# A change to a kernel

A Trainium2 kernel in Tile. Each change is traced through the code before it is run; then its result is given, and at the end why.

## The inputs

From the reference program:

~~~python
kernel_name = 'mk_sandwich_d4_jaxref_r8_0198a7'
~~~

The reference program's inputs, by name, type and shape:

~~~text
L0_attn_x: float32 [8, 256, 128]
L0_attn_w_q: float32 [128, 1024]
L0_attn_w_k: float32 [128, 1024]
L0_attn_w_v: float32 [128, 2048]
L0_attn_w_a: float32 [128, 16]
L0_attn_w_b: float32 [128, 16]
L0_attn_w_g: float32 [128, 2048]
L0_attn_w_out: float32 [2048, 128]
L0_attn_A_log: float32 [16]
L0_attn_dt_bias: float32 [16]
L0_attn_conv_q: float32 [1024, 4]
L0_attn_conv_k: float32 [1024, 4]
L0_attn_conv_v: float32 [2048, 4]
L0_attn_norm_w: float32 [128]
L0_ffn_wqkv: float32 [2, 128, 1536]
L0_ffn_q_scale: float32 [2, 64]
L0_ffn_k_scale: float32 [2, 64]
L0_ffn_wo: float32 [2, 512, 128]
L0_ffn_ln_g: float32 [2, 128]
L0_ffn_ln_b: float32 [2, 128]
L0_ffn_w1: float32 [2, 128, 682]
L0_ffn_b1: float32 [2, 682]
L0_ffn_w2: float32 [2, 341, 128]
L0_ffn_b2: float32 [2, 128]
L1_attn_W1_q: float32 [64, 256]
L1_attn_W2_q: float32 [64, 256]
L1_attn_W1_k: float32 [64, 128]
L1_attn_W2_k: float32 [64, 128]
L1_attn_Wv: float32 [128, 128]
L1_attn_bv: float32 [128]
L1_attn_Wo: float32 [128, 128]
L1_attn_bo: float32 [128]
L1_ffn_w1_w: float32 [512, 128]
L1_ffn_w1_s: float32 [512]
L1_ffn_w2_w: float32 [512, 128]
L1_ffn_w2_s: float32 [512]
L1_ffn_h1_w: float32 [512, 512]
L1_ffn_h1_s: float32 [512]
L1_ffn_h2_w: float32 [512, 512]
L1_ffn_h2_s: float32 [512]
L1_ffn_w3_w: float32 [128, 512]
L1_ffn_w3_s: float32 [128]
L2_attn_Wq: float32 [128, 1024]
L2_attn_Wk: float32 [128, 1024]
L2_attn_Wv: float32 [128, 1024]
L2_attn_Wo: float32 [1024, 128]
L2_ffn_gate_W: float32 [128, 8]
L2_ffn_gate_b: float32 [8]
L2_ffn_expert_W: float32 [8, 128, 128]
L2_ffn_expert_b: float32 [8, 128]
L3_attn_ln1_w: float32 [128]
L3_attn_ln1_b: float32 [128]
L3_attn_ln2_w: float32 [128]
L3_attn_ln2_b: float32 [128]
L3_attn_m1_W_in: float32 [512, 128]
L3_attn_m1_conv_w: float32 [256, 4]
L3_attn_m1_conv_b: float32 [256]
L3_attn_m1_W_xp: float32 [136, 256]
L3_attn_m1_W_dt: float32 [256, 8]
L3_attn_m1_dt_b: float32 [256]
L3_attn_m1_A_log: float32 [256, 64]
L3_attn_m1_D: float32 [256]
L3_attn_m1_W_out: float32 [128, 256]
L3_attn_m2_W_in: float32 [512, 128]
L3_attn_m2_conv_w: float32 [256, 4]
L3_attn_m2_conv_b: float32 [256]
L3_attn_m2_W_xp: float32 [136, 256]
L3_attn_m2_W_dt: float32 [256, 8]
L3_attn_m2_dt_b: float32 [256]
L3_attn_m2_A_log: float32 [256, 64]
L3_attn_m2_D: float32 [256]
L3_attn_m2_W_out: float32 [128, 256]
L3_ffn_w_gate: int32 [384, 128]
L3_ffn_w_up: int32 [384, 128]
L3_ffn_w_down: int32 [128, 384]
~~~

## The kernel

This version passes the check below. Parts that the changes do not touch are left out, as marked.

~~~python
from contextlib import ExitStack
import numpy as np
import concourse.bass as bass
import concourse.tile as tile
from concourse import mybir
F32 = mybir.dt.float32
BF16 = mybir.dt.bfloat16
I32 = mybir.dt.int32
AF = mybir.ActivationFunctionType
ALU = mybir.AluOpType
AX = mybir.AxisListType
PSUM = bass.MemoryType.PSUM
P = 128
NB = 8
L = 256
NT = NB * L // P
D = 128
EPS = 1e-5
NEG = -1e30
LEVELS = (1, 2, 4, 8, 16, 32)
LOG1P = (
    1.0, -0.49999892711639404, 0.33329710364341736, -0.24951615929603577,
# ... lines 23 to 27 left out
    row, col = i[:, None], i[None, :]
# ... lines 29 to 119 left out
class Ctx:
    def __init__(self, tc, I, es):
        self.tc, self.nc, self.I = tc, tc.nc, I
        self.const = es.enter_context(tc.tile_pool(name="const", bufs=1))
        self.small = es.enter_context(tc.tile_pool(name="small", bufs=4))
        self.turn = 0
    def load(self, name, shape, pool=None, ap=None, dtype=F32, bcast=False, eng=None):
        pool = pool or self.const
        t = pool.tile(shape, dtype, name="w_" + name)
        ap = self.I[name] if ap is None else ap
        if bcast:
            ap = ap.partition_broadcast(P)
        (eng or self.nc.sync).dma_start(out=t, in_=ap)
        return t
    def evac(self, out, in_, eng=None):
        if eng is None:
            self.turn ^= 1
            eng = "sv"[self.turn]
        if eng == "s":
            self.nc.scalar.copy(out, in_)
        else:
            self.nc.vector.tensor_copy(out, in_)
    def rsqrt(self, out, in_, bias, scale=1.0):
        self.nc.scalar.activation(out, in_, AF.Sqrt, bias=bias, scale=scale)
        self.nc.vector.reciprocal(out, out)
    def layernorm(self, dst, src, n):
        nc = self.nc
        st = self.small.tile([P, n, 6], F32, name="ln_st")
        mv = self.small.tile([P, n, 2], F32, name="ln_mv")
        rs = self.small.tile([P, n], F32, name="ln_rs")
        for i in range(n):
            nc.vector.bn_stats(out=st[:, i, :], in_=src[:, i, :])
            nc.vector.bn_aggr(out=mv[:, i, :], in_=st[:, i, :])
        self.rsqrt(rs, mv[:, :, 1], self.eps)
        for i in range(n):
            nc.vector.tensor_scalar(dst[:, i, :], src[:, i, :], mv[:, i, 0:1], rs[:, i:i + 1], ALU.subtract, ALU.mult)
    def add_normed(self, pool, y, i0, n):
        t = pool.tile([P, n, D], F32, name="yn")
        self.layernorm(t, y, n)
        xs = self.x[:, i0:i0 + n, :]
        self.nc.gpsimd.tensor_tensor(xs, xs, t, ALU.add)
    def normed_T(self, pool, psum, dst, off, keep=None, tag="a", xtag=None):
        nc = self.nc
        if off:
            nc.gpsimd.memset(dst[:, :, 0:off], 0.0)
        for g in range(NT // 4):
            xn = keep[:, 4 * g:4 * g + 4, :] if keep is not None else pool.tile([P, 4, D], F32, name="xn", tag=xtag or "xn")
            self.layernorm(xn, self.x[:, 4 * g:4 * g + 4, :], 4)
            self.transposed(psum, dst[:, 2 * g:2 * g + 2, off:off + L], xn, tag)
    def transposed(self, psum, dst, src, tag="a"):
        ps = psum.tile([P, 512], F32, name="ps_t", tag=tag)
        for j in range(4):
            self.nc.tensor.transpose(ps[:, j * P:(j + 1) * P], src[:, j, :], self.ident)
        self.evac(dst, ps.rearrange("p (b t) -> p b t", t=L))
    def softplus(self, pool, out, z, n, name):
        nc = self.nc
        u = pool.tile([P, n], F32, name=name + "_u")
        acc = pool.tile([P, n], F32, name=name + "_acc")
        nc.scalar.activation(u, z, AF.Abs)
        nc.scalar.activation(u, u, AF.Exp, scale=-1.0)
        nc.vector.tensor_scalar(acc, u, LOG1P[-1], None, ALU.mult)
        for c in LOG1P[-2::-1]:
            nc.vector.scalar_tensor_tensor(acc, acc, c, u, ALU.add, ALU.mult)
        nc.vector.scalar_tensor_tensor(out, z, 0.0, acc, ALU.max, ALU.add)
def over(ap, n, axis):
    a = ap.unsqueeze(axis)
    s = list(a.shape)
    s[axis] = n
    return a.to_broadcast(s)
def l0_attn(k):
    nc, I, x = k.nc, k.I, k.x
    R2, H4, C2 = range(2), range(4), range(2)
    HALF = (slice(0, 64), slice(64, 128))
    with ExitStack() as es:
        w = es.enter_context(k.tc.tile_pool(name="l0a_w", bufs=1))
        raw = es.enter_context(k.tc.tile_pool(name="l0a_raw", bufs=1))
        s1 = es.enter_context(k.tc.tile_pool(name="l0a_s1", bufs=1))
        s2 = es.enter_context(k.tc.tile_pool(name="l0a_s2", bufs=2))
        s3 = es.enter_context(k.tc.tile_pool(name="l0a_s3", bufs=3))
        psum = es.enter_context(k.tc.tile_pool(name="l0a_ps", bufs=2, space=PSUM))
        psum2 = es.enter_context(k.tc.tile_pool(name="l0a_ps2", bufs=3, space=PSUM))
        def pa():
            return psum.tile([P, 512], F32, name="ps_a", tag="a")
        def pb():
            return psum2.tile([P, 2, 512], F32, name="ps_b", tag="b")
        after = k.load("c_after", [P, P], w)
        causal, ident16 = w.tile([P, P], BF16, name="causal"), w.tile([P, P], BF16, name="ident16")
# ... lines 207 to 209 left out
        levels, ident64 = k.load("c_levels", [P, len(LEVELS), 64], w), k.load("c_ident64", [P, 64], w)
# ... lines 211 to 214 left out
        wk = [w.tile([P, 4, 2048], F32, name=f"wk{h}", tag="wk") for h in range(2)]
        wg = [w.tile([P, 1024], F32, name=f"wg{h}", tag="wg") for h in range(2)]
        wo = [w.tile([P, 8, D], F32, name=f"wo{h}", tag="wo") for h in range(2)]
        def weights(h):
            for j in range(4):
                sl = slice(j * 512, (j + 1) * 512)
                wr = raw.tile([P, 512], F32, name="wr")
                nc.sync.dma_start(out=wr, in_=I["l0a_w"][h, :, sl])
                for tap in range(4):
                    cv = raw.tile([P, 512], F32, name="cv", bufs=2)
                    nc.scalar.dma_start(out=cv, in_=I["l0a_conv"][h, tap, sl].partition_broadcast(P))
                    nc.vector.tensor_tensor(wk[h][:, tap, sl], wr, cv, ALU.mult)
            nc.sync.dma_start(out=wg[h], in_=I["l0a_wg"][:, h * 1024:(h + 1) * 1024])
            nc.sync.dma_start(out=wo[h], in_=I["l0a_wout"][8 * h:8 * h + 8].rearrange("h p d -> p h d"))
            nc.vector.tensor_scalar(wo[h], wo[h], norm_w, None, ALU.mult)
        xT = s1.tile([P, NB, 3 + L], F32, name="xT")
        k.normed_T(s2, psum, xT, 3, xtag="gU")
        weights(0)
        def gates(name):
            return s1.tile([P, NT, 16], F32, name=name)
        beta, g, eG, eGd = gates("beta"), gates("g"), gates("eG"), gates("eGd")
        ps = pa()
# ... lines 237 to 243 left out
        flat = "p i h -> p (i h)"
# ... lines 245 to 248 left out
        ps = pa()
# ... lines 250 to 256 left out
        ysb = s1.tile([P, NT, D], F32, name="ysb")
        Yfs = []
        for j in C2:
            t = s1.tile([P, 8, P], F32, name=f"Yf{j}")
            nc.gpsimd.memset(t[64:128, :, 0:64], 0.0)
            Yfs.append(t)
        def slots(ap):
            return ap.rearrange("p (r s) -> p s r", r=2)
        def pairs(ap):
            return ap.rearrange("p (s r) -> p s r", r=2)
        def prepare(h2, b, c, o):
            i, h0 = 2 * b + c, 8 * h2
            qk = s2.tile([P, 2, 8, 64], F32, name="qk")
            v = s3.tile([P, 8, P], F32, name="v")
# ... lines 271 to 280 left out
            var = s1.tile([P, 5, 8, 64], F32, name="var")
            sq = var[:, 0:2].rearrange("p a h d -> p (a h d)")
            nc.gpsimd.tensor_tensor(sq, qkf, qkf, ALU.mult)
            rr = s2.tile([P, 2, 8], F32, name="rr")
            nc.vector.tensor_reduce(rr, var[:, 0:2], AX.X, ALU.add)
            k.rsqrt(rr, rr, k.eps6)
            cf = s2.tile([P, 5, 8], F32, name="cf")
# ... lines 288 to 300 left out
            if c == 0:
                o["kd"] = s2.tile([P, 8, 64], F32, name="kd")
# ... lines 303 to 305 left out
            T = s2.tile([P, 4, 3, P], F32, name="T")
            todo = [(T[:, p, n, :], n, p) for n in range(3) for p in H4]
            dsts = [T[:, :, n, :] for n in range(3)]
            if c:
                o["T2"] = T2 = s1.tile([P, 4, 2, P], F32, name="T2")
# ... lines 311 to 316 left out
            E = s1.tile([P, 8, P], F32, name="E")
            pe = pb()
            for r in R2:
                gh = g[:, i, h0 + 4 * r:h0 + 4 * r + 4]
                gU = s2.tile([P, 4, P], F32, name="gU")
# ... lines 322 to 340 left out
            o["M"] = M = s2.tile([P, 8, P], F32, name="M")
            o["Q"] = Q = s2.tile([P, 8, P], F32, name="Q")
# ... lines 343 to 346 left out
        def blocks(ps, at, lhs, rhs):
            for first in R2:
                for p in H4:
                    for hf in R2:
                        r = first ^ hf
                        nc.tensor.matmul(
                            ps[HALF[hf], r, at + p * 64:at + (p + 1) * 64], lhs[HALF[hf], 4 * r + p, :], rhs(HALF[hf], 4 * r + p),
                            start=True, stop=True,
                        )
        def inverses(os, Yf):
            XY, Z = {}, {}
            for n in range(len(LEVELS)):
                last = n == len(LEVELS) - 1
                for c in C2:
                    Ps = s2.tile([P, 8, 64], F32, name="Ps")
                    nc.gpsimd.tensor_tensor(Ps, os[c]["M"][:, :, 0:64], over(levels[:, n, :], 8, 1), ALU.mult)
                    ps = pb()
                    if n == 0:
                        t = XY[c] = s3.tile([P, 2, 8, 64], F32, name="XY")
# ... lines 366 to 368 left out
                    else:
                        X = XY[c][:, 0]
                        blocks(ps, 0, Ps, lambda rows, h: X[rows, h, :])
                        Z[c] = s2.tile([P, 8, 64], F32, name="Z")
# ... lines 373 to 375 left out
                for c in C2:
                    X, Y = XY[c][:, 0], XY[c][:, 1]
# ... lines 378 to 392 left out
            for c in C2:
# ... lines 394 to 396 left out
                Z[c] = s2.tile([P, 8, 64], F32, name="Z")
# ... lines 398 to 403 left out
        def outputs(h2, b, c, o, Yf, S):
# ... lines 405 to 407 left out
            if c:
                ps = pb()
                for p in H4:
                    for r in R2:
                        nc.tensor.matmul(ps[:, r, p * P:(p + 1) * P], o["T2"][HALF[r], p, 1, :], S[HALF[r], p, :], start=True, stop=True)
                nc.vector.tensor_tensor(v, ps.rearrange(heads, t=P), v, ALU.add)
            ps = pb()
            for h in range(8):
                nc.tensor.matmul(ps[:, h // 4, (h % 4) * P:(h % 4 + 1) * P], Yf[:, h, :], v[:, h, :], start=True, stop=True)
            dl = s2.tile([P, 8, P], F32, name="dl")
            nc.scalar.copy(dl.rearrange("p h t -> p (h t)"), ps.rearrange("p r c -> p (r c)"))
            if c == 0:
                ps = pa()
                for p in H4:
                    for r in R2:
                        nc.tensor.matmul(ps[HALF[r], p * P:(p + 1) * P], o["kd"][:, 2 * p + r, :], dl[:, 4 * r + p, :], start=True, stop=True)
                k.evac(S.rearrange("p h t -> p (h t)"), ps)
            po = pb()
            for h in range(8):
                r, p = divmod(h, 4)
                nc.tensor.matmul(po[:, r, p * P:(p + 1) * P], Q[:, h, :], dl[:, h, :], start=True, stop=c == 0)
                if c:
                    nc.tensor.matmul(po[:, r, p * P:(p + 1) * P], o["T2"][HALF[r], p, 0, :], S[HALF[r], p, :], start=False, stop=True)
            pg = pb()
            for r in R2:
                nc.tensor.matmul(pg[:, r, :], xT[:, b, 3 + c * P:3 + (c + 1) * P], wg[h2][:, r * 512:(r + 1) * 512], start=True, stop=True)
            gate = s2.tile([P, 8, P], F32, name="gate")
            nc.scalar.activation(gate.rearrange("p h t -> p (h t)"), pg.rearrange("p r c -> p (r c)"), AF.Silu)
            osq = s1.tile([P, 8, P], F32, name="osq", tag="E")
            nc.scalar.activation(osq.rearrange("p h t -> p (h t)"), po.rearrange("p r c -> p (r c)"), AF.Square)
            rs = s2.tile([P, 8], F32, name="rs")
# ... lines 439 to 443 left out
            yT = s2.tile([P, 8, P], F32, name="yT", tag="dl")
            for r in R2:
                ps = pa()
                for p in H4:
                    nc.tensor.transpose(ps[:, p * P:(p + 1) * P], gate[:, 4 * r + p, :], k.ident)
                k.evac(yT[:, 4 * r:4 * r + 4, :].rearrange("p h t -> p (h t)"), ps)
            ps = pa()
            for h in range(8):
                nc.tensor.matmul(ps[:, 0:D], yT[:, h, :], wo[h2][:, h, :], start=h == 0, stop=h == 7)
            if h2 == 0:
                k.evac(ysb[:, i, :], ps[:, 0:D])
            else:
                nc.vector.tensor_tensor(ysb[:, i, :], ps[:, 0:D], ysb[:, i, :], ALU.add)
        for h2 in range(2):
            if h2:
                weights(1)
            for b in range(NB):
                os = [{}, {}]
                S = s2.tile([P, 4, P], F32, name="S")
# ... lines 463 to 469 left out
def load_l0_ffn(k, pool):
# ... lines 471 to 476 left out
    for l in range(2):
        w = {}
        for n, shape in (("wqkv", [P, 1536]), ("wo", [P, 4, D]), ("w1", [P, 768]), ("w2", [P, 3, D])):
            w[n] = pool.tile(shape, F32, name=f"w_l0f_{n}{l}")
            k.nc.sync.dma_start(out=w[n], in_=k.I["l0f_" + n][l])
        w["qs"] = pool.tile([P, 2, 64], F32, name=f"w_l0f_qs{l}")
        k.nc.scalar.dma_start(out=w["qs"], in_=k.I["l0f_qs"][l].partition_broadcast(P))
        k.l0f.append(w)
def l0_ffn(k):
    nc, I = k.nc, k.I
    with ExitStack() as es:
        s1 = es.enter_context(k.tc.tile_pool(name="l0f_s1", bufs=1))
        s2 = es.enter_context(k.tc.tile_pool(name="l0f_s2", bufs=2))
        psum = es.enter_context(k.tc.tile_pool(name="l0f_ps", bufs=4, space=PSUM))
        psum2 = es.enter_context(k.tc.tile_pool(name="l0f_ps2", bufs=2, space=PSUM))
        def pa():
            return psum.tile([P, 512], F32, name="ps_a", tag="a")
        def pb():
            return psum2.tile([P, 1024], F32, name="ps_b", tag="b")
        y = s1.tile([P, NT, D], F32, name="y")
        for gq in range(4):
            k.layernorm(y[:, 4 * gq:4 * gq + 4], k.x[:, 4 * gq:4 * gq + 4], 4)
        hT = s1.tile([P, NB, L + 1], F32, name="hT")
        nc.gpsimd.memset(hT[64:128, :, 0:1], 0.0)
        tabs = []
        for l in range(2):
            tb, qs = s1.tile([P, 2, 2, 2, 64], F32, name=f"tab{l}"), k.l0f[l]["qs"]
# ... lines 504 to 507 left out
        def attention(l, b):
            w, tb = k.l0f[l], tabs[l]
            V = s2.tile([P, 2, 512], F32, name="V")
            T = s2.tile([P, 2, 4, 2, P], F32, name="T", tag="T")
            for c in range(2):
                lhsT = hT[:, b, c * P:(c + 1) * P]
                qk = s2.tile([P, 2, 8, 64], F32, name="qk")
                for j in range(3):
                    ps = pa()
                    nc.tensor.matmul(ps, lhsT, w["wqkv"][:, j * 512:(j + 1) * 512], start=True, stop=True)
                    k.evac(qk[:, j].rearrange("p h d -> p (h d)") if j < 2 else V[:, c, :], ps)
                sq = s2.tile([P, 2, 8, 64], F32, name="sq", tag="sq")
                nc.gpsimd.tensor_tensor(sq, qk, qk, ALU.mult)
                rn = s2.tile([P, 2, 8], F32, name="rn")
                nc.vector.tensor_reduce(rn, sq, AX.X, ALU.add)
# ... lines 523 to 528 left out
                t2 = s2.tile([P, 2, 8, 64], F32, name="t2", tag="sq")
                for d, e in ((0, 32), (32, 0)):
                    nc.gpsimd.tensor_tensor(t2[:, :, :, d:d + 32], qk[:, :, :, e:e + 32], over(tb[:, c, 1, :, d:d + 32], 8, 2), ALU.mult)
                nc.vector.tensor_tensor(qk, qk, over(tb[:, c, 0], 8, 2), ALU.mult)
                nc.vector.tensor_tensor(qk, qk, t2, ALU.add)
                for n in range(2):
                    ps = pa()
                    for hp in range(4):
                        nc.tensor.transpose(ps[:, hp * P:(hp + 1) * P], qk[:, n, 2 * hp:2 * hp + 2, :], k.ident)
                    k.evac(T[:, n, :, c, :], ps.rearrange("p (h t) -> p h t", t=P))
            for c in range(2):
                nk, nh = (c + 1) * P, 8 // (c + 1)
                sums = s2.tile([P, 8], F32, name="sums")
                po = pa()
                for u in range(c + 1):
                    ps = pb()
                    hps = range(u * nh // 2, (u + 1) * nh // 2)
                    heads = [2 * hp + r for r in range(2) for hp in hps]
                    for i, h in enumerate(heads):
                        rows = slice(64 * (h % 2), 64 * (h % 2) + 64)
                        nc.tensor.matmul(ps[:, i * nk:(i + 1) * nk], T[rows, 0, h // 2, c, :], T[rows, 1, h // 2, 0:c + 1, :], start=True, stop=True)
                    s = s2.tile([P, nh, nk], F32, name="s", tag="s")
                    nc.vector.tensor_tensor(s, ps.rearrange("p (h t) -> p h t", t=nk), over(k.band[:, L - nk:L], nh, 1), ALU.add)
                    mx = s2.tile([P, nh], F32, name="mx", tag="mx")
                    nc.vector.tensor_reduce(mx, s, AX.X, ALU.max, negate=True)
                    for i, h in enumerate(heads):
                        nc.scalar.activation(s[:, i, :], s[:, i, :], AF.Exp, bias=mx[:, i:i + 1], accum_out=sums[:, h:h + 1])
                    pT = s2.tile([P, nh * (c + 1), P], F32, name="pT", tag="pT")
                    sb = s.rearrange("p h (k t) -> p (h k) t", t=P)
                    for q in range(2):
                        ps = pa()
                        for j in range(4):
                            nc.tensor.transpose(ps[:, j * P:(j + 1) * P], sb[:, 4 * q + j, :], k.ident)
                        k.evac(pT[:, 4 * q:4 * q + 4, :].rearrange("p h t -> p (h t)"), ps)
                    for i, h in enumerate(heads):
                        for kb in range(c + 1):
                            nc.tensor.matmul(po[:, h * 64:(h + 1) * 64], pT[:, i * (c + 1) + kb, :], V[:, kb, h * 64:(h + 1) * 64], start=kb == 0, stop=kb == c)
                nc.vector.reciprocal(sums, sums)
                o = s2.tile([P, 8, 64], F32, name="o", tag="o")
                nc.vector.tensor_tensor(o, po.rearrange("p (h d) -> p h d", d=64), over(sums, 64, 2), ALU.mult)
                ps = pa()
                for j in range(4):
                    nc.tensor.transpose(ps[:, j * P:(j + 1) * P], o[:, 2 * j:2 * j + 2, :], k.ident)
                oT = s2.tile([P, 4, P], F32, name="oT", tag="oT")
                k.evac(oT.rearrange("p h t -> p (h t)"), ps)
# ... lines 574 to 578 left out
        def feed_forward(l, b0):
            w = k.l0f[l]
            ps = pa()
            for j in range(4):
                i, o = 2 * b0 + j, slice(j * 64, (j + 1) * 64)
                nc.tensor.matmul(ps[:, o], k.shift, y[:, i, 64:128], start=True, stop=j % 2 == 0)
                if j % 2:
                    nc.tensor.matmul(ps[:, o], k.carry, y[:, i - 1, 64:128], start=False, stop=True)
            h = s2.tile([P, 4, D], F32, name="h", tag="o")
            nc.gpsimd.tensor_copy(h[:, :, 0:64], y[:, 2 * b0:2 * b0 + 4, 0:64])
            k.evac(h[:, :, 64:128], ps[:, 0:256].rearrange("p (i d) -> p i d", d=64))
            k.layernorm(h, h, 4)
            ps = pa()
            for j in range(4):
                nc.tensor.transpose(ps[:, j * P:(j + 1) * P], h[:, j, :], k.ident)
            hn = s2.tile([P, 512], F32, name="hn", tag="oT")
            nc.vector.tensor_scalar(hn, ps, k.l0f_lng[:, l:l + 1], k.l0f_lnb[:, l:l + 1], ALU.mult, ALU.add)
            hh = s2.tile([P, 3, 512], F32, name="hh", tag="T")
            for j in range(3):
# ... lines 598 to 600 left out
                gl = s2.tile([P, 512], F32, name="gl")
# ... lines 602 to 604 left out
            for t in range(4):
                o = slice(t * D, (t + 1) * D)
                nc.tensor.matmul(ps[:, o], k.ones[0:1, :], k.l0f_b2[:, l, :], start=True, stop=False)
                for j in range(3):
# ... lines 609 to 611 left out
        for l in range(2):
            for b0 in range(0, NB, 2):
                ps = pa()
                for j in range(4):
                    nc.tensor.transpose(ps[:, j * P:(j + 1) * P], y[:, 2 * b0 + j, :], k.ident)
                ps3 = ps.rearrange("p (b t) -> p b t", t=L)
                k.evac(hT[0:64, b0:b0 + 2, 0:L], ps3[0:64])
# ... lines 619 to 624 left out
def load_l1_attn(k, pool):
    k.l1a_w, k.l1a_wp = k.load("l1a_w", [P, 384], pool), k.load("l1a_wp", [P, P], pool)
    k.l1a_wo, k.l1a_b = k.load("l1a_wo", [P, P], pool), k.load("l1a_b", [1, 2, D], pool)
    k.plucker = k.load("c_plucker", [P, 16, 6], pool)
def l1_attn(k):
    nc = k.nc
    with ExitStack() as es:
        s1 = es.enter_context(k.tc.tile_pool(name="l1a_s1", bufs=1))
        s2 = es.enter_context(k.tc.tile_pool(name="l1a_s2", bufs=2))
        psum = es.enter_context(k.tc.tile_pool(name="l1a_ps", bufs=4, space=PSUM))
        psum4 = es.enter_context(k.tc.tile_pool(name="l1a_ps4", bufs=1, space=PSUM))
        def pa():
            return psum.tile([P, 512], F32, name="ps_a", tag="a")
        xT = s1.tile([P, NB, 1 + L], F32, name="xT")
        k.normed_T(s2, psum, xT, 1)
        lps, vas = [], []
        for j in range(2):
            lp = s1.tile([P, 32, 32], F32, name=f"lp{j}")
            nc.gpsimd.memset(lp, 0.0)
            va = s1.tile([P, 2, 16, 9], F32, name=f"va{j}")
            nc.gpsimd.memset(va, 1.0)
            lps.append(lp)
            vas.append(va)
        for b in range(NB):
            T = s2.tile([P, 2, 4, 2, P], F32, name="T")
            va = vas[b % 2]
            for c in range(2):
# ... lines 652 to 655 left out
                pp = s2.tile([P, 2, 2, 64], F32, name="pp")
# ... lines 657 to 659 left out
                prod = s2.tile([P, 32, 4, 4], F32, name="prod")
                nc.vector.tensor_tensor(prod, over(pq[:, 0], 4, 3), over(pq[:, 1], 4, 2), ALU.mult)
                ln = s2.tile([P, 32, 6], F32, name="ln")
                for o, i in ((0, 0), (3, 1), (5, 2)):
                    nc.vector.tensor_tensor(ln[:, :, o:o + 3 - i], prod[:, :, i, i + 1:4], prod[:, :, i + 1:4, i], ALU.subtract)
                sq = s2.tile([P, 32, 6], F32, name="sq")
                nc.gpsimd.tensor_tensor(sq, ln, ln, ALU.mult)
                rn = s2.tile([P, 32], F32, name="rn")
                nc.vector.tensor_reduce(rn, sq, AX.X, ALU.add)
# ... lines 669 to 672 left out
                kl, kp, kr = ln[:, 16:32], lp[:, 16:32, 0:6], rn[:, 16:32]
                nc.gpsimd.tensor_tensor(kl, kl, k.plucker, ALU.mult)
                ends = "p h (a b) -> p h a b"
                nc.vector.tensor_tensor(
# ... lines 677 to 680 left out
                for n in range(2):
                    ps = pa()
                    for g in range(4):
                        nc.tensor.transpose(ps[:, g * P:(g + 1) * P], lp[:, 16 * n + 4 * g:16 * n + 4 * g + 4, :], k.ident)
                    k.evac(T[:, n, :, c, :], ps.rearrange("p (g t) -> p g t", t=P))
            p0 = s2.tile([P, 4, 4, L], F32, name="p0")
            p1 = s2.tile([P, 4, 4, P], F32, name="p1")
            for kc, g0, ng in ((0, 0, 2), (0, 2, 2), (1, 0, 4)):
                nq = L if kc == 0 else P
                ps = psum4.tile([P, 4, 512], F32, name="ps_s")
                for g in range(ng):
                    for r in range(4):
                        rows = slice(32 * r, 32 * r + 6)
                        nc.tensor.matmul(ps[:, r, g * nq:(g + 1) * nq], T[rows, 1, g0 + g, kc, :], T[rows, 0, g0 + g, kc:2, :], start=True, stop=True)
                dst = p1 if kc else p0[:, :, g0:g0 + 2, :]
                nc.scalar.activation(dst, ps.rearrange("p r (g t) -> p r g t", t=nq), AF.Exp)
            for pm in (p0[:, :, :, 0:P], p1):
                for r in range(4):
                    nc.gpsimd.tensor_tensor(pm[:, r], pm[:, r], over(k.upto, 4, 1), ALU.mult)
            y = s2.tile([P, 2, D], F32, name="y")
            for c in range(2):
                ps = pa()
                for h in range(16):
                    o = slice(9 * h, 9 * h + 9)
                    nc.tensor.matmul(ps[:, o], p0[:, h % 4, h // 4, c * P:(c + 1) * P], va[:, 0, h, :], start=True, stop=c == 0)
                    if c:
                        nc.tensor.matmul(ps[:, o], p1[:, h % 4, h // 4, :], va[:, 1, h, :], start=False, stop=True)
                ph = ps[:, 0:144].rearrange("p (h d) -> p h d", d=9)
                ri = s2.tile([P, 16], F32, name="ri")
                nc.vector.reciprocal(ri, ph[:, :, 8])
                o = s2.tile([P, 16, 8], F32, name="o")
                nc.vector.tensor_tensor(o, ph[:, :, 0:8], over(ri, 8, 2), ALU.mult)
                ps = pa()
                nc.tensor.transpose(ps[:, 0:P], o.rearrange("p h d -> p (h d)"), k.ident)
                oT = s2.tile([P, P], F32, name="oT")
                k.evac(oT, ps[:, 0:P])
# ... lines 717 to 721 left out
def load_l1_ffn(k, pool):
    k.l1f_w12, k.l1f_h = k.load("l1f_w12", [P, 2, 512], pool), k.load("l1f_h", [P, 2, 4, 512], pool)
    k.l1f_w3, k.l1f_s = k.load("l1f_w3", [P, 4, D], pool), k.load("l1f_s", [P, 4, 4], pool)
    k.l1f_s3 = k.load("l1f_s3", [P, D], pool, bcast=True)
def l1_ffn(k):
    nc = k.nc
    with ExitStack() as es:
        s1 = es.enter_context(k.tc.tile_pool(name="l1f_s1", bufs=1))
        s2 = es.enter_context(k.tc.tile_pool(name="l1f_s2", bufs=2))
        psum = es.enter_context(k.tc.tile_pool(name="l1f_ps", bufs=8, space=PSUM))
        def pa():
            return psum.tile([P, 512], F32, name="ps_a", tag="a")
        xT = s1.tile([P, NB, L], F32, name="xT")
        k.normed_T(s2, psum, xT, 0)
        s = k.l1f_s
        for blk in range(4):
            rhs = xT[:, 2 * blk:2 * blk + 2, :]
            h = s2.tile([P, 4, 512], F32, name="h0")
            for oc in range(4):
                p1, p2 = pa(), pa()
                o = slice(oc * P, (oc + 1) * P)
                nc.tensor.matmul(p1, k.l1f_w12[:, 0, o], rhs, start=True, stop=True)
                nc.tensor.matmul(p2, k.l1f_w12[:, 1, o], rhs, start=True, stop=True)
                sl = s2.tile([P, 512], F32, name="sl")
                nc.scalar.activation(sl, p1, AF.Silu, scale=s[:, 0, oc:oc + 1])
                nc.vector.scalar_tensor_tensor(h[:, oc, :], p2, s[:, 1, oc:oc + 1], sl, ALU.mult, ALU.mult)
            for n in range(2):
                hn = s2.tile([P, 4, 512], F32, name=f"h{n + 1}")
                for oc in range(4):
                    ps = pa()
                    for kc in range(4):
                        nc.tensor.matmul(ps, k.l1f_h[:, n, kc, oc * P:(oc + 1) * P], h[:, kc, :], start=kc == 0, stop=kc == 3)
                    nc.scalar.activation(hn[:, oc, :], ps, AF.Gelu, scale=s[:, 2 + n, oc:oc + 1])
                h = hn
            ps = pa()
# ... lines 757 to 759 left out
            y = s2.tile([P, 4, D], F32, name="y")
            nc.vector.tensor_tensor(y, ps.rearrange("p (i d) -> p i d", d=D), over(k.l1f_s3, 4, 1), ALU.mult)
            k.add_normed(s2, y, 4 * blk, 4)
def load_l2_attn(k, pool):
    k.l2a_w, k.l2a_wo = k.load("l2a_w", [P, 3, 1024], pool), k.load("l2a_wo", [P, 8, D], pool)
def l2_attn(k):
    nc = k.nc
    with ExitStack() as es:
        s1 = es.enter_context(k.tc.tile_pool(name="l2a_s1", bufs=1))
        s2 = es.enter_context(k.tc.tile_pool(name="l2a_s2", bufs=2))
        psum = es.enter_context(k.tc.tile_pool(name="l2a_ps", bufs=4, space=PSUM))
        psum2 = es.enter_context(k.tc.tile_pool(name="l2a_ps2", bufs=2, space=PSUM))
        def pa():
            return psum.tile([P, 512], F32, name="ps_a", tag="a")
        xT = s1.tile([P, NB, L], F32, name="xT")
        k.normed_T(s2, psum, xT, 0)
        for b in range(NB):
            T = s2.tile([P, 8, 2, L], F32, name="T", bufs=1)
# ... lines 778 to 782 left out
            V = s2.tile([P, 2, 1024], F32, name="V")
# ... lines 784 to 788 left out
            oT = s2.tile([P, 8, L], F32, name="oT")
            for u in range(4):
                heads = [4 * u + 2 * hl + r for r in range(2) for hl in range(2)]
                s = s2.tile([P, 2, 4, L], F32, name="s")
                m = s2.tile([P, 8, 4], F32, name="m")
                for c in range(2):
                    ps = psum2.tile([P, 1024], F32, name="ps_b", tag="b")
                    for i, h in enumerate(heads):
                        rows = slice(64 * (h % 2), 64 * (h % 2) + 64)
                        nc.tensor.matmul(ps[:, i * L:(i + 1) * L], T[rows, h // 2, 0, c * P:(c + 1) * P], T[rows, h // 2, 1, :], start=True, stop=True)
                    mc = m[:, 4 * c:4 * c + 4, :]
                    ps3 = ps.rearrange("p (n t) -> p n t", t=64)
# ... lines 801 to 803 left out
                    nc.vector.tensor_tensor(s[:, c].rearrange("p h (j t) -> p (h j) t", t=64), ps3, over(mc.rearrange("p h j -> p (h j)"), 64, 2), ALU.subtract)
                    nc.scalar.activation(s[:, c], s[:, c], AF.Exp, scale=0.125)
                sj = s.rearrange("p c h (j t) -> p (c h j) t", t=64)
                l = s2.tile([P, 8, 4], F32, name="l")
                nc.vector.tensor_reduce(l.rearrange("p h j -> p (h j)"), sj, AX.X, ALU.add)
                a = s2.tile([P, 8, 3], F32, name="a")
                nc.vector.tensor_tensor(a, m[:, :, 0:3], m[:, :, 1:4], ALU.subtract)
                nc.scalar.activation(a, a, AF.Exp, scale=0.125)
                t = s2.tile([P, 8], F32, name="t")
                for j in range(1, 4):
                    nc.vector.tensor_tensor(t, a[:, :, j - 1], l[:, :, j - 1], ALU.mult)
                    nc.vector.tensor_tensor(l[:, :, j], t, l[:, :, j], ALU.add)
                wt = s2.tile([P, 8, 4], F32, name="wt")
                nc.vector.reciprocal(wt, l)
                nc.vector.tensor_tensor(a, a, wt[:, :, 0:3], ALU.mult)
                for j in (2, 1, 0):
                    nc.vector.tensor_tensor(wt[:, :, j], wt[:, :, j + 1], a[:, :, j], ALU.mult)
                nc.gpsimd.tensor_tensor(sj, sj, over(wt.rearrange("p h j -> p (h j)"), 64, 2), ALU.mult)
                pT = s2.tile([P, 4, 2, 2, P], F32, name="pT")
                for i in range(4):
                    ps = pa()
                    for kb in range(2):
                        for c in range(2):
                            o = (2 * kb + c) * P
                            nc.tensor.transpose(ps[:, o:o + P], s[:, c, i, kb * P:(kb + 1) * P], k.ident)
                    k.evac(pT[:, i].rearrange("p k c t -> p (k c t)"), ps)
                ps = pa()
                for i, h in enumerate(heads):
                    rows, o = slice(64 * (h % 2), 64 * (h % 2) + 64), (i % 2) * L
                    for kb in range(2):
                        nc.tensor.matmul(ps[rows, o:o + L], V[:, kb, h * 64:(h + 1) * 64], pT[:, i, kb, :, :], start=kb == 0, stop=kb == 1)
                k.evac(oT[:, 2 * u:2 * u + 2, :].rearrange("p h t -> p (h t)"), ps)
            ps = pa()
# ... lines 837 to 839 left out
            y = s2.tile([P, 2, D], F32, name="y")
            k.evac(y.rearrange("p i d -> p (i d)"), ps[:, 0:256])
            k.add_normed(s2, y, 2 * b, 2)
def load_l2_ffn(k, pool):
    k.l2f_gw, k.l2f_gb = k.load("l2f_gw", [P, 8], pool), k.load("l2f_gb", [P, 8], pool, bcast=True)
    k.l2f_w, k.l2f_b = k.load("l2f_w", [P, 8, D], pool), k.load("l2f_b", [1, 8 * D], pool)
    k.rank = k.load("c_rank", [P, NT, 8], pool)
def l2_ffn(k):
    nc = k.nc
    with ExitStack() as es:
        s1 = es.enter_context(k.tc.tile_pool(name="l2f_s1", bufs=1))
        s2 = es.enter_context(k.tc.tile_pool(name="l2f_s2", bufs=2))
        psum = es.enter_context(k.tc.tile_pool(name="l2f_ps", bufs=4, space=PSUM))
        psum2 = es.enter_context(k.tc.tile_pool(name="l2f_ps2", bufs=2, space=PSUM))
        xT = s1.tile([P, NB, L], F32, name="xT")
        k.normed_T(s2, psum, xT, 0)
        def lhsT(i):
            return xT[:, i // 2, (i % 2) * P:(i % 2 + 1) * P]
        def routing(name):
            return s1.tile([P, NT, 8], F32, name=name)
        ps = psum.tile([P, 512], F32, name="ps_g", tag="a")
# ... lines 861 to 863 left out
        best = s1.tile([P, NT], F32, name="best")
# ... lines 865 to 868 left out
        v.tensor_tensor(p, p, over(best, 8, 2), ALU.subtract)
        nc.scalar.activation(p, p, AF.Exp)
        v.tensor_reduce(best, p, AX.X, ALU.add)
        v.reciprocal(best, best)
        v.tensor_tensor(p, p, over(best, 8, 2), ALU.mult)
        def first_of_best(mask, of):
            v.tensor_reduce(best, of, AX.X, ALU.max)
            v.tensor_tensor(e, of, over(best, 8, 2), ALU.is_equal)
            v.tensor_tensor(e, e, k.rank, ALU.mult)
            v.tensor_reduce(best, e, AX.X, ALU.max)
            v.tensor_tensor(mask, e, over(best, 8, 2), ALU.is_equal)
# ... lines 880 to 889 left out
        for b in range(NB):
            y = s2.tile([P, 2, D], F32, name="y")
            for c in range(2):
                i = 2 * b + c
                ps = psum2.tile([P, 1024], F32, name="ps_e", tag="b")
                for j in range(2):
                    o = slice(512 * j, 512 * j + 512)
                    nc.tensor.matmul(ps[:, o], lhsT(i), wf[:, o], start=True, stop=False)
                    nc.tensor.matmul(ps[:, o], k.ones[0:1, :], k.l2f_b[:, o], start=False, stop=True)
                ye = s2.tile([P, 8, D], F32, name="ye")
# ... lines 900 to 902 left out
def load_l3_attn(k, pool):
    k.flip = k.load("c_flip", [P, P], pool)
    k.l3a_ln = k.load("l3a_ln", [P, 4, D], pool, bcast=True)
    k.l3a = []
    for m in ("m1", "m2"):
        shapes = {"win": [P, 512], "wxp": [P, 2, 136], "wdt": [9, 256], "wout": [P, 2, D], "alog": [P, 2, 64], "cols": [P, 2, 3]}
        w = {n: k.load(f"l3a_{m}_{n}", s, pool) for n, s in shapes.items()}
        k.l3a.append(w)
def l3_attn(k):
    nc = k.nc
    U = 2 * L
    with ExitStack() as es:
        s1 = es.enter_context(k.tc.tile_pool(name="l3a_s1", bufs=1))
        s2 = es.enter_context(k.tc.tile_pool(name="l3a_s2", bufs=2))
        s3 = es.enter_context(k.tc.tile_pool(name="l3a_s3", bufs=3))
        s4 = es.enter_context(k.tc.tile_pool(name="l3a_s4", bufs=4))
        dram = es.enter_context(k.tc.tile_pool(name="l3a_d", bufs=2, space=bass.MemoryType.DRAM))
        psum = es.enter_context(k.tc.tile_pool(name="l3a_ps", bufs=2, space=PSUM))
        psumd = es.enter_context(k.tc.tile_pool(name="l3a_psd", bufs=2, space=PSUM))
        psumy = es.enter_context(k.tc.tile_pool(name="l3a_psy", bufs=1, space=PSUM))
        def pa():
            return psum.tile([P, 512], F32, name="ps_a", tag="a")
        for m, w in enumerate(k.l3a):
            w["wk"] = s1.tile([P, 4, 256], F32, name="wk", bufs=2)
            cv = k.load(f"l3a_m{m + 1}_conv", [P, 4, 256], s2, bcast=True)
            nc.vector.tensor_tensor(w["wk"], cv, over(w["win"][:, 0:256], 4, 1), ALU.mult)
            w["A"] = s1.tile([P, 2, 64], F32, name="A", bufs=2)
            nc.scalar.activation(w["A"], w["alog"], AF.Exp)
            nc.vector.tensor_scalar(w["A"], w["A"], 1e-20, -1.0, ALU.max, ALU.mult)
        xTs, los = [], []
        for j in range(2):
            t = s1.tile([P, 2, 3 + L], F32, name=f"xT{j}")
            nc.gpsimd.memset(t[:, :, 0:3], 0.0)
            xTs.append(t)
            t = s1.tile([9, U], F32, name=f"lo{j}")
            nc.gpsimd.memset(t, 1.0)
            los.append(t)
        xns, x1s = {}, {}
        def prologue(u, o):
            g, m = divmod(u, 2)
            w = k.l3a[m]
            if m == 0:
                xs = xns[g] = s2.tile([P, 4, D], F32, name="xn")
                k.layernorm(xs, k.x[:, 4 * g:4 * g + 4, :], 4)
                yield
                k.layernorm(xs, xs, 4)
                nc.gpsimd.tensor_tensor(xs, xs, over(k.l3a_ln[:, 0, :], 4, 1), ALU.mult)
                nc.gpsimd.tensor_tensor(xs, xs, over(k.l3a_ln[:, 1, :], 4, 1), ALU.add)
                yield
            xT, lo = xTs[u % 2], los[u % 2]
            ps = pa()
            for j in range(4):
                d = slice(j * P, (j + 1) * P)
                if m == 0:
                    nc.tensor.transpose(ps[:, d], xns[g][:, j, :], k.ident)
                else:
                    nc.tensor.matmul(ps[:, d], xns[g][:, j ^ 1, :], k.flip, start=True, stop=True)
            nc.vector.tensor_copy(xT[:, :, 3:3 + L], ps.rearrange("p (b t) -> p b t", t=L))
            yield
            xc, sz = s2.tile([P, 2, U], F32, name="xc"), s2.tile([P, 2, U], F32, name="sz")
            for ec in range(2):
                ps = pa()
                for tap in range(4):
                    nc.tensor.matmul(ps, w["wk"][:, tap, ec * P:(ec + 1) * P], xT[:, :, tap:tap + L], start=tap == 0, stop=tap == 3)
                nc.scalar.activation(xc[:, ec, :], ps, AF.Silu, bias=w["cols"][:, ec, 0:1])
            for ec in range(2):
                ps = pa()
                nc.tensor.matmul(ps, w["win"][:, 256 + ec * P:256 + (ec + 1) * P], xT[:, :, 3:3 + L], start=True, stop=True)
                nc.scalar.activation(sz[:, ec, :], ps, AF.Silu)
            yield
            ps = pa()
            for ec in range(2):
                nc.tensor.matmul(ps, w["wxp"][:, ec, 8:136], xc[:, ec, :], start=ec == 0, stop=ec == 1)
            BC = s2.tile([P, U], F32, name="BC")
            nc.scalar.copy(BC, ps)
            bc = dram.tile([P, U], F32, name="bc")
            nc.sync.dma_start(out=bc, in_=BC)
            pl = pa()
            for ec in range(2):
                nc.tensor.matmul(pl[0:8, :], w["wxp"][:, ec, 0:8], xc[:, ec, :], start=ec == 0, stop=ec == 1)
            nc.scalar.copy(lo[0:8, :], pl[0:8, :])
            yield
            un, zr = s2.tile([P, 2, U], F32, name="sp_u"), s2.tile([P, 2, U], F32, name="sp_z")
            for ec in range(2):
                ps = pa()
                nc.tensor.matmul(ps, w["wdt"][:, ec * P:(ec + 1) * P], lo, start=True, stop=True)
                nc.scalar.activation(un[:, ec, :], ps, AF.Abs)
                nc.vector.tensor_scalar(zr[:, ec, :], ps, 0.0, None, ALU.max)
            nc.scalar.activation(un, un, AF.Exp, scale=-1.0)
            yield
            dt = s2.tile([P, 2, U], F32, name="dt")
            nc.vector.tensor_scalar(dt, un, LOG1P[-1], None, ALU.mult)
            for n, c in enumerate(LOG1P[-2::-1]):
                nc.vector.scalar_tensor_tensor(dt, dt, c, un, ALU.add, ALU.mult)
                if n % 2:
                    yield
            nc.vector.tensor_tensor(dt, dt, zr, ALU.add)
            dtx = s2.tile([P, 2, U], F32, name="dtx")
            nc.gpsimd.tensor_tensor(dtx, dt, xc, ALU.mult)
            nc.vector.memset(dt.rearrange("p e (b t) -> p e b t", t=L)[:, :, :, 0:1], 1e23)
            o.update(xc=xc, sz=sz, bc=bc.rearrange("(a n) t -> n a t", a=2), dt=dt, dtx=dtx)
            yield
        def epilogue(u, o):
            g, m = divmod(u, 2)
            w, py = k.l3a[m], o["py"]
            t = s2.tile([P, 2, U], F32, name="t", tag="sp_u")
            for ec in range(2):
                nc.vector.scalar_tensor_tensor(t[:, ec, :], o["xc"][:, ec, :], w["cols"][:, ec, 2:3], py[:, ec, :], ALU.mult, ALU.add)
            nc.gpsimd.tensor_tensor(t, o["sz"], t, ALU.mult)
            yield
            ps = pa()
            for j in range(4):
                for ec in range(2):
                    nc.tensor.matmul(ps[:, j * D:(j + 1) * D], t[:, ec, j * P:(j + 1) * P], w["wout"][:, ec, :], start=ec == 0, stop=ec == 1)
            xs = s2.tile([P, 4, D], F32, name=f"x1{m}")
            nc.scalar.copy(xs.rearrange("p i d -> p (i d)"), ps)
            yield
            if m == 0:
                x1s[g] = xs
                return
            ps = pa()
            for j in range(4):
                nc.tensor.matmul(ps[:, j * D:(j + 1) * D], k.flip, xs[:, j ^ 1, :], start=True, stop=True)
            xs = x1s[g]
            nc.vector.tensor_tensor(xs, ps.rearrange("p (i d) -> p i d", d=D), xs, ALU.add)
            yield
            k.layernorm(xs, xs, 4)
            nc.gpsimd.tensor_tensor(xs, xs, over(k.l3a_ln[:, 2, :], 4, 1), ALU.mult)
            nc.gpsimd.tensor_tensor(xs, xs, over(k.l3a_ln[:, 3, :], 4, 1), ALU.add)
            nc.gpsimd.tensor_tensor(xs, xs, xns[g], ALU.add)
            yield
            k.add_normed(s2, xs, 4 * g, 4)
        units = 8
        made = [{} for _ in range(units)]
        for _ in prologue(0, made[0]):
            pass
        behind = iter(())
        for u in range(units):
            o, w = made[u], k.l3a[u % 2]
            ahead = prologue(u + 1, made[u + 1]) if u + 1 < units else iter(())
            o["py"] = psumy.tile([P, 2, U], F32, name="ps_y")
            for n in range(64):
                BCs = s4.tile([P, 2, U], F32, name="BCs")
                nc.sync.dma_start(out=BCs, in_=o["bc"][n].partition_broadcast(P))
                h = psumd.tile([P, 2, U], F32, name="ps_h")
                for ec in range(2):
                    nc.scalar.activation(h[:, ec, :], o["dt"][:, ec, :], AF.Exp, scale=w["A"][:, ec, n:n + 1])
                db = s3.tile([P, 2, U], F32, name="db")
                nc.gpsimd.tensor_tensor(db, o["dtx"], over(BCs[:, 0, :], 2, 1), ALU.mult)
                flat = h.rearrange("p e t -> p (e t)")
                nc.vector.tensor_tensor_scan(flat, flat, db.rearrange("p e t -> p (e t)"), 0.0, ALU.mult, ALU.add)
                hc = s3.tile([P, 2, U], F32, name="hc")
                nc.vector.tensor_tensor(hc, h, over(BCs[:, 1, :], 2, 1), ALU.mult)
                for ec in range(2):
                    nc.tensor.matmul(o["py"][:, ec, :], k.ident, hc[:, ec, :], start=n == 0, stop=n == 63)
                if n % 2:
                    next(behind, None)
                if n % 3 == 2:
                    next(ahead, None)
            for _ in ahead:
                pass
            for _ in behind:
                pass
            behind = epilogue(u, o)
        for _ in behind:
            pass
def load_l3_ffn(k, pool):
    wi, di = k.load("l3f_w", [P, 2, 384], pool, dtype=I32), k.load("l3f_wd", [P, 3, D], pool, dtype=I32)
    k.l3f_w = pool.tile([P, 2, 384], F32, name="l3f_wf")
    k.l3f_wd = pool.tile([P, 3, D], F32, name="l3f_wdf")
    for f, i in ((k.l3f_w, wi), (k.l3f_wd, di)):
        k.nc.vector.tensor_scalar(f, i, 1.0 / 127.0, None, ALU.mult)
def l3_ffn(k):
    nc = k.nc
    with ExitStack() as es:
        s1 = es.enter_context(k.tc.tile_pool(name="l3f_s1", bufs=1))
        s2 = es.enter_context(k.tc.tile_pool(name="l3f_s2", bufs=2))
        psum = es.enter_context(k.tc.tile_pool(name="l3f_ps", bufs=8, space=PSUM))
        def pa():
            return psum.tile([P, 512], F32, name="ps_a", tag="a")
        xT = s1.tile([P, NB, L], F32, name="xT")
        k.normed_T(s2, psum, xT, 0)
        for blk in range(4):
            rhs = xT[:, 2 * blk:2 * blk + 2, :]
            h = s2.tile([P, 3, 512], F32, name="h")
            for oc in range(3):
                pg, pu = pa(), pa()
                o = slice(oc * P, (oc + 1) * P)
                nc.tensor.matmul(pg, k.l3f_w[:, 0, o], rhs, start=True, stop=True)
                nc.tensor.matmul(pu, k.l3f_w[:, 1, o], rhs, start=True, stop=True)
                sl = s2.tile([P, 512], F32, name="sl")
# ... lines 1094 to 1099 left out
            y = s2.tile([P, 4, D], F32, name="y")
            k.evac(y.rearrange("p i d -> p (i d)"), ps)
            k.add_normed(s2, y, 4 * blk, 4)
LAYERS = [
# ... lines 1104 to 1112 left out
def program(tc, I, out, layers):
    nc = tc.nc
    with ExitStack() as es:
        k = Ctx(tc, I, es)
        k.x = k.const.tile([P, NT, D], F32, name="x")
        nc.sync.dma_start(out=k.x, in_=I["x"].rearrange("i p d -> p i d"))
        for n in ("ident", "ones", "upto"):
            setattr(k, n, k.load("c_" + n, [P, P]))
        k.eps = k.const.tile([P, 1], F32, name="eps")
        nc.vector.memset(k.eps, EPS)
        k.eps6 = k.const.tile([P, 1], F32, name="eps6")
        nc.vector.memset(k.eps6, 1e-6)
        layers = list(layers)
        while layers and layers[0][0] is None:
            layers.pop(0)[1](k)
        pools = []
        for n, _ in enumerate(layers):
            m = len(layers) - 1 - n
            cm = tc.tile_pool(name=f"w{m}", bufs=1)
            pools.append((cm, cm.__enter__()))
        for (load, _), (_, pool) in zip(layers, pools[::-1]):
            load(k, pool)
        for _, layer in layers:
            layer(k)
            pools.pop()[0].__exit__(None, None, None)
        nc.sync.dma_start(out=out.rearrange("i p d -> p i d"), in_=k.x)
def kernel(**inputs):
    import concourse.bacc as bacc
    from concourse.bass_utils import run_bass_kernel_spmd
    arrays = {n: np.asarray(a) for n, a in inputs.items()}
    feeds = laid_out(arrays) | {"c_" + n: a for n, a in shape_constants().items()}
    nc = bacc.Bacc("TRN2", target_bir_lowering=False, num_devices=1)
    aps = {
        n: nc.dram_tensor(f"in_{n}", a.shape, mybir.dt.from_np(a.dtype), kind="ExternalInput").ap()
        for n, a in feeds.items()
    }
    out = nc.dram_tensor("out_0", (NT, P, D), F32, kind="ExternalOutput").ap()
    with tile.TileContext(nc) as tc:
        program(tc, aps, out, LAYERS)
    r = run_bass_kernel_spmd(nc, [{f"in_{n}": a for n, a in feeds.items()}], core_ids=[0])
    return r.results[0]["out_0"].reshape(NB, L, D)
~~~

## The check

Each version is built for the chip and then run in the instruction-level simulator with its race detector on. The run must end, and the outputs must be finite and agree with the reference within bounds. A version can fail by a data race, a semaphore race, a deadlock, NaN or inf, wrong values, a read of memory that it has not written, or a refusal by the build. The simulator fills memory that was never written with NaN and refuses most reads of bytes that still belong to an earlier tile. Tile gives a tile its slot at its first write; tiles of one tag take their slots in the order in which the code first writes them, while other ready work may be reordered; a deadlock over slots is found when the kernel is built. The race detector takes semaphore waits and drains, with what follows from them, as order. Queue order serves between TensorE's matmuls and transposes, except in the row-tile case below; on another engine it does not order a compute instruction's write after an earlier compute instruction's read, whatever the distance. It also counts as data races, when nothing orders them, two engines on one PSUM bank and 32-partition quadrant, reads included; two matmuls from different row tiles of one tiling mode into one bank and quadrant; and two Pool instructions in which different Q7 cores both read or both write the same 16 partitions, the cores being counted from each operand's start partition. A wait on an engine's compute instruction covers its earlier compute instructions. Most reads of SBUF or PSUM bytes last written under another tensor's name are refused, padding included.

## Change 1, to the kernel above

~~~diff
--- before.py
+++ after.py
@@ -938,6 +938,8 @@
             nc.gpsimd.memset(t, 1.0)
             los.append(t)
         xns, x1s = {}, {}
+        HALF = (slice(0, 64), slice(64, 128))
+        ident64 = k.load("c_ident64", [P, 64], s1)
         def prologue(u, o):
             g, m = divmod(u, 2)
             w = k.l3a[m]
@@ -972,11 +974,17 @@
             yield
             ps = pa()
             for ec in range(2):
-                nc.tensor.matmul(ps, w["wxp"][:, ec, 8:136], xc[:, ec, :], start=ec == 0, stop=ec == 1)
-            BC = s2.tile([P, U], F32, name="BC")
-            nc.scalar.copy(BC, ps)
-            bc = dram.tile([P, U], F32, name="bc")
-            nc.sync.dma_start(out=bc, in_=BC)
+                nc.tensor.matmul(ps[0:64, :], w["wxp"][:, ec, 72:136], xc[:, ec, :], start=ec == 0, stop=ec == 1)
+            C = s2.tile([64, U], F32, name="C")
+            nc.scalar.copy(C, ps[0:64, :])
+            cd = dram.tile([64, U], F32, name="cd")
+            nc.sync.dma_start(out=cd, in_=C)
+            ps = pa()
+            for j in range(4):
+                for ec in range(2):
+                    nc.tensor.matmul(ps[:, j * 64:(j + 1) * 64], xc[:, ec, j * P:(j + 1) * P], w["wxp"][:, ec, 8:72], start=ec == 0, stop=ec == 1)
+            B = s2.tile([P, 4, 64], F32, name="B")
+            nc.scalar.copy(B.rearrange("p j n -> p (j n)"), ps[:, 0:256])
             pl = pa()
             for ec in range(2):
                 nc.tensor.matmul(pl[0:8, :], w["wxp"][:, ec, 0:8], xc[:, ec, :], start=ec == 0, stop=ec == 1)
@@ -1000,7 +1008,14 @@
             dtx = s2.tile([P, 2, U], F32, name="dtx")
             nc.gpsimd.tensor_tensor(dtx, dt, xc, ALU.mult)
             nc.vector.memset(dt.rearrange("p e (b t) -> p e b t", t=L)[:, :, :, 0:1], 1e23)
-            o.update(xc=xc, sz=sz, bc=bc.rearrange("(a n) t -> n a t", a=2), dt=dt, dtx=dtx)
+            yield
+            dtxT = s2.tile([P, 4, 2, P], F32, name="dtxT")
+            for j in range(2):
+                ps = pa()
+                for n, (t, ec) in enumerate(((2 * j, 0), (2 * j, 1), (2 * j + 1, 0), (2 * j + 1, 1))):
+                    nc.tensor.transpose(ps[:, n * P:(n + 1) * P], dtx[:, ec, t * P:(t + 1) * P], k.ident)
+                nc.scalar.copy(dtxT[:, 2 * j:2 * j + 2].rearrange("p j e c -> p (j e c)"), ps)
+            o.update(xc=xc, sz=sz, cd=cd, dt=dt, dtxT=dtxT, B=B)
             yield
         def epilogue(u, o):
             g, m = divmod(u, 2)
@@ -1041,18 +1056,38 @@
             o, w = made[u], k.l3a[u % 2]
             ahead = prologue(u + 1, made[u + 1]) if u + 1 < units else iter(())
             o["py"] = psumy.tile([P, 2, U], F32, name="ps_y")
+            diags = {}
+            def diag(n):
+                t = s3.tile([P, 2, 4, 64], F32, name="dB")
+                bn = o["B"].rearrange("p j n -> p n j")[:, n:n + 2, :]
+                nc.gpsimd.tensor_tensor(t, over(over(ident64, 4, 1), 2, 1), over(bn, 64, 3), ALU.mult)
+                diags[n], diags[n + 1] = t[:, 0], t[:, 1]
+            def inputs(n):
+                ps = psumd.tile([P, 2, U], F32, name="ps_h")
+                d = diags.pop(n)
+                for j in range(4):
+                    for first in range(2):
+                        for hf in range(2):
+                            ec, rows = first ^ hf, HALF[hf]
+                            c = j * P + hf * 64
+                            nc.tensor.matmul(ps[:, ec, c:c + 64], o["dtxT"][rows, j, ec, :], d[rows, j, :], start=True, stop=True)
+                return ps
+            diag(0)
             for n in range(64):
-                BCs = s4.tile([P, 2, U], F32, name="BCs")
-                nc.sync.dma_start(out=BCs, in_=o["bc"][n].partition_broadcast(P))
-                h = psumd.tile([P, 2, U], F32, name="ps_h")
+                if n % 2 == 0 and n < 62:
+                    diag(n + 2)
+                Cs = s4.tile([P, U], F32, name="Cs")
+                nc.sync.dma_start(out=Cs, in_=o["cd"][n].partition_broadcast(P))
+                dA = s3.tile([P, 2, U], F32, name="dA")
                 for ec in range(2):
-                    nc.scalar.activation(h[:, ec, :], o["dt"][:, ec, :], AF.Exp, scale=w["A"][:, ec, n:n + 1])
-                db = s3.tile([P, 2, U], F32, name="db")
-                nc.gpsimd.tensor_tensor(db, o["dtx"], over(BCs[:, 0, :], 2, 1), ALU.mult)
-                flat = h.rearrange("p e t -> p (e t)")
-                nc.vector.tensor_tensor_scan(flat, flat, db.rearrange("p e t -> p (e t)"), 0.0, ALU.mult, ALU.add)
+                    nc.scalar.activation(dA[:, ec, :], o["dt"][:, ec, :], AF.Exp, scale=w["A"][:, ec, n:n + 1])
+                db = inputs(n)
+                on_v = n % 5 == 4
+                h = db if on_v else s3.tile([P, 2, U], F32, name="h")
+                flat = "p e t -> p (e t)"
+                nc.vector.tensor_tensor_scan(h.rearrange(flat), dA.rearrange(flat), db.rearrange(flat), 0.0, ALU.mult, ALU.add)
                 hc = s3.tile([P, 2, U], F32, name="hc")
-                nc.vector.tensor_tensor(hc, h, over(BCs[:, 1, :], 2, 1), ALU.mult)
+                (nc.vector if on_v else nc.gpsimd).tensor_tensor(hc, h, over(Cs, 2, 1), ALU.mult)
                 for ec in range(2):
                     nc.tensor.matmul(o["py"][:, ec, :], k.ident, hc[:, ec, :], start=n == 0, stop=n == 63)
                 if n % 2:
~~~

### Trace

1. The hunks, in order.
- Hunk 1: adds `HALF` (partitions 0:64, 64:128) and loads `c_ident64` as a [128, 64] tile in `s1`.
- Hunk 2: `BC`/`bc` go. C is formed from `wxp` columns 72:136 into `ps[0:64, :]`, copied to `C` [64, 512] and sent to DRAM tile `cd`. B is formed token-major from columns 8:72 into `ps[:, 0:256]` and copied to `B` [128, 4, 64]. One more `pa()` tile (tag "a").
- Hunk 3: one more `yield`; `dtx` is transposed into `dtxT` [128, 4, 2, 128] through two `pa()` tiles.
- Hunk 4: `diag` (GpSimd, tag `dB`, 3 slots) and `inputs` (16 matmuls into `ps_h`, 2 slots of 2 banks). `Cs` replaces `BCs`; `dA` and, except when `n % 5 == 4`, `h` move to SBUF; the scan reads `db` from PSUM; the `hc` product runs on VectorE when `n % 5 == 4`, otherwise on GpSimd.

2. Columns. The old code split the 128 rows with `"(a n) t -> n a t", a=2`: `BCs[:, 0]` is row n, column 8+n of `wxp`, multiplied into `dtx`; `BCs[:, 1]` is row 64+n, column 72+n. The new B takes 8:72 and C takes 72:136. These agree. `C` is copied from `ps[0:64, :]`, exactly what the two matmuls wrote, and `cd[n]` for n = 0..63 is covered by the DMA from `C`.

3. B accumulation. Four groups share one bank: j=0 columns 0:64 with start at ec=0, stop at ec=1, then j=1 columns 64:128, and so on. Does a later start spoil an open group? The Trainium skill, "PSUM — Partial Sum Buffer", says a first matmul clears the bank's bits, not its data; each group closes before the next opens. `B[p, j, n]` is B of token 128j+p, and the copy reads only the written columns 0:256.

4. `dtxT`. For j=0 the slots n=0..3 hold (t, ec) = (0,0), (0,1), (1,0), (1,1); the destination order `(j e c)` over `dtxT[:, 0:2]` is the same. j=1 gives t=2,3. So `dtxT[p, t, ec, c] = dtx[c, ec, 128t+p]`, all 1024 elements per partition written.

5. Values in `inputs`. `diag` gives `t[p, a, j, q] = ident64[p, q] * B[p, j, n+a]`: `over(over(ident64, 4, 1), 2, 1)` is [128, 2, 4, 64] and `over(bn, 64, 3)` is [128, 2, 4, 64]. The matmul gives `out[c', q] = sum over p in rows of dtxT[p, j, ec, c'] * d[p, j, q]`. With `ident64[p, q]` equal to 1 at q = p mod 64 this is `dtx[c', ec, 128j+64hf+q] * B`, landing at column `j * P + hf * 64 + q`, the same token. The contents of `c_ident64` are set in `shape_constants`, which is left out. Coverage: (first, hf) = (0,0), (0,1), (1,0), (1,1) give (ec, hf) = (0,0), (1,1), (1,0), (0,1), so both banks are written over columns 0:512.

6. `diags` bookkeeping. `diag(0)` makes 0, 1; n=0 makes 2, 3; n=30 makes 32, 33; n=60 makes 62, 63; n=62 makes none. Every `pop(n)` finds its key, and `n:n + 2` ends at 64. At most two `dB` tiles are needed together, against 3 slots.

7. Row tiles and banks in `inputs`. `ps_h` is [128, 2, 512] fp32, so ec selects the bank. Rows 0:64 are row tile 0, rows 64:128 row tile 64, and every output spans all four quadrants. Order for j=0:
- m0: tile 0, bank 0, columns 0:64
- m1: tile 64, bank 1, columns 64:128
- m2: tile 0, bank 1, columns 0:64
- m3: tile 64, bank 0, columns 64:128

j=1 begins with m4: tile 0, bank 0, columns 128:192. So m1 and m2 are neighbours from different row tiles into bank 1, and m3 and m4 likewise into bank 0. The same holds for j=3, m13 and m14. Does anything order m1 before m2?

8. The `first ^ hf` order separates m0/m1 and m2/m3 by bank, but not m1/m2. The Trainium skill, "PSUM — Partial Sum Buffer", says different row tiles may not reach one bank at the same time and that software has to synchronise them. All 16 matmuls write one tile on one engine, over disjoint columns. Their inputs are `dtxT` and `d`, and the parts that m1 and m2 read are complete before m0; neither m1 nor m2 reads the other's output, and no instruction of another engine lies between them. Tile gives two TensorE instructions queue order only, and the check does not accept queue order across row tiles.

9. Comparison with `blocks` in `l0_attn`, which also takes its bank from `first ^ hf`. There the output is `ps[HALF[hf], r, ...]`: row tile hf writes only partitions `HALF[hf]`, so two row tiles in one bank use different quadrants. Here the output is `ps[:, ec, c:c + 64]` with 128 stationary columns, so the quadrants coincide. The `T2` matmuls in `outputs` give each row tile its own bank r. The line that closes the hazard in those places has no counterpart in `inputs`, and the pair m1/m2 stands at u=0, n=0.

10. Operand legality. The scan has `dA` in SBUF and `db` in PSUM, one PSUM input. When `on_v`, `h` is `db`, written in place in fp32, and VectorE reads it with `Cs` from SBUF. Otherwise `h` is an SBUF tile, so GpSimd never touches PSUM. All GpSimd operands start at partition 0. In the matmuls both operands start at the same partition, 0 or 64.

11. Slots. PSUM: `psum` 2 banks, `psumd` 4, `psumy` 2, total 8, as before. The extra `yield` makes the prologue one step longer; `for _ in ahead` drains it before unit u+1 reads `o["B"]`. `B` and `dtxT` have 2 slots: unit u+1's are written while unit u's are read, and unit u−1's are finished. The three `pa()` tiles in hunk 2 are each copied out before a third is needed.

12. SBUF growth per partition. Removed: `BC` 4 KiB, `BCs` 16, `db` 12, total 32. Added: `C` 4, `B` 2, `dtxT` 8, `dB` 6, `Cs` 8, `dA` 12, `h` 12, `ident64` 0.25, total 52.25. Growth is about 20 KiB. Summing printed tiles: `s2` old about 96 KiB, `s3` 24, `s4` 16, `s1` about 17, weights and constants about 30, roughly 183; the new total is near 203 against about 208 usable. The layer list is left out, so the exact total cannot be formed; a refusal for space is possible, not shown.

13. Weighing. Values, coverage and slots hold. A space refusal would come first but is uncertain. The row-tile pair m1/m2 into bank 1, all quadrants, has no wait between it on any schedule and is met in the first `inputs(0)`. The forecast is a data race in PSUM.

Verdict before the run: it fails with a data race (chance of passing: 30 in 100).

### Result

The version failed with a data race.

~~~text
PsumBankConflict: PSUM bank conflict (core 0): PE WRITE(ps_h_27406) and the earlier PE WRITE(ps_h_27406) both use PSUM bank 3, partitions 0-31, and nothing orders them: the earlier instruction is PE instruction #16696 and engine PE is only synchronized with PE instructions through #16690. PSUM collision: two Tensor Engine matmuls from different row tiles (stationary operands at SBUF partitions 64 and 0, tiling mode 64x128) write the same PSUM bank quadrant (partitions 0-127 and 0-127) without ordering. The PE array runs different row tiles of one tiling mode concurrently; on trn2 this is NRT error 1004 (PSUM_COLLISION) at 4 or more fp32 columns per matmul and silently wrong sums at 1-2 columns.
Prior Instruction I-27408 :  PE Matmult out=[dt.float32@ps_h_27406_set+576:[[1024, 128], [1, 64]]] in=[dt.float32@dB_27397_set+32768:[[512, 64], [1, 64]], dt.float32@dtxT_27383_set+65664:[[1024, 64], [1, 128]]] start_tensor_calc=True stop_tensor_calc=True tile_size=(64, 128) tile_position=(64, 0) 
Current Instruction I-27409 :  PE Matmult out=[dt.float32@ps_h_27406_set+512:[[1024, 128], [1, 64]]] in=[dt.float32@dB_27397_set:[[512, 64], [1, 64]], dt.float32@dtxT_27383_set+128:[[1024, 64], [1, 128]]] start_tensor_calc=True stop_tensor_calc=True tile_size=(64, 128) tile_position=(0, 0) 
~~~

## Trying a fix

Steps 7 to 9 found it. The message's I-27408 (offset +576, rows from 64) and I-27409 (offset +512, rows from 0) are m1 and m2, both in `ps_h_27406`, bank 3. A diagonal over all 128 rows leaves one row tile and keeps the column order that the scan reads.

~~~diff
--- before.py
+++ after.py
@@ -939,6 +939,4 @@
             los.append(t)
         xns, x1s = {}, {}
-        HALF = (slice(0, 64), slice(64, 128))
-        ident64 = k.load("c_ident64", [P, 64], s1)
         def prologue(u, o):
             g, m = divmod(u, 2)
@@ -1059,22 +1057,18 @@
             diags = {}
             def diag(n):
-                t = s3.tile([P, 2, 4, 64], F32, name="dB")
-                bn = o["B"].rearrange("p j n -> p n j")[:, n:n + 2, :]
-                nc.gpsimd.tensor_tensor(t, over(over(ident64, 4, 1), 2, 1), over(bn, 64, 3), ALU.mult)
-                diags[n], diags[n + 1] = t[:, 0], t[:, 1]
+                t = s3.tile([P, 4, P], F32, name="dB")
+                nc.gpsimd.tensor_tensor(t, over(k.ident, 4, 1), over(o["B"][:, :, n], P, 2), ALU.mult)
+                diags[n] = t
             def inputs(n):
                 ps = psumd.tile([P, 2, U], F32, name="ps_h")
                 d = diags.pop(n)
                 for j in range(4):
-                    for first in range(2):
-                        for hf in range(2):
-                            ec, rows = first ^ hf, HALF[hf]
-                            c = j * P + hf * 64
-                            nc.tensor.matmul(ps[:, ec, c:c + 64], o["dtxT"][rows, j, ec, :], d[rows, j, :], start=True, stop=True)
+                    for ec in range(2):
+                        nc.tensor.matmul(ps[:, ec, j * P:(j + 1) * P], o["dtxT"][:, j, ec, :], d[:, j, :], start=True, stop=True)
                 return ps
             diag(0)
             for n in range(64):
-                if n % 2 == 0 and n < 62:
-                    diag(n + 2)
+                if n < 63:
+                    diag(n + 1)
                 Cs = s4.tile([P, U], F32, name="Cs")
                 nc.sync.dma_start(out=Cs, in_=o["cd"][n].partition_broadcast(P))
~~~

Each matmul in `inputs` now contracts all 128 partitions, so no two row tiles exist there; eight outputs of 128 columns cover both banks. `dB` holds [4, 128] per step, 2 KiB as before, with two of three slots needed, and `ident64` goes, so space does not grow. `diag` makes keys 0 to 63. The remaining risk is a second fault, such as a race or wrong values, later in the scan loop that the early stop hid. Chance of passing: 83 in 100.

The patched version passed the check.

The pass bears out the cause and shows that the full-height diagonal yields agreeing values; a chip was not used. The patch cures the fault: `inputs` has one row tile left, with no wait added. It gives up the two 64-row halves and the paired `dB` build: eight matmuls replace 16, and `diag` runs 64 times a unit instead of 32, each time with an output as large as before. Nothing else printed in `l3_attn` needs mending.

## Why change 1 failed

The rule that decides the case is in the message and in the Trainium skill, "PSUM — Partial Sum Buffer": matmuls from different row tiles of one tiling mode must not write one bank and quadrant unsynchronised.

Before the change nothing in the scan loop could break it. ScalarE filled `ps_h`, and the loop's own matmuls used all 128 rows of `k.ident`; those that `prologue` and `epilogue` issue during it all have operands that start at partition 0.

A chip would be harmed by the failing version: at 64 columns per matmul, the page and the message both give error 1004.

The trace in hindsight. Steps 7 to 9 decided it, and the pair named there is the one reported. A figure in step 12 is false: the printed `s2` tiles of the old `l3_attn` sum to about 84 KiB per partition, not 96, so its totals of 183 and 203 stand about 12 KiB too high and the doubt over space was overstated. Step 12's other sums recount (removed 32 KiB, added 52.25 KiB); its figure for weights and constants was an estimate. The result settles that doubt: the kernel was built and simulated, so space was not refused. Step 5 rested on the unseen contents of `c_ident64`; the failing run stopped before values were compared, and the patched version uses `k.ident` instead. The second pair named, m3/m4 in the other bank, was not reported, since the run stopped at the first; the patched version removes it as well.

To carry over. When a change puts matmuls on different row tiles of one tiling mode, work out bank and quadrants for each: on trn2 the outputs of two such row tiles must differ in bank or in quadrant, or the matmuls must be separated by a wait or an explicit drain. Interleaving the issue order does not by itself separate them when their outputs share a bank and a quadrant.
